# A change to a kernel

A Trainium2 kernel in Tile for eight cores. Each change is traced through the code before it is run; then its result is given, and at the end why.

## The inputs

From the reference program:

~~~python
kernel_name = 'mk_conv_seq_d1_conv_nchw256_4bc06a'
_drawn_inputs = setup_float32
def setup_float32(seed: int = 0):
    np.random.seed(seed)
    _w = jnp.asarray
    def _rec_inputs():
        import jax
        import jax.numpy as jnp
        _gk = jax.random.key(0)
        x = 7.22e-05 + 1 * jax.random.normal(jax.random.fold_in(_gk, 1), (32, 256, 32, 32), jnp.float32)
        return x
    x = _rec_inputs()
    def _L0_conv_setup():
        import jax, jax.numpy as jnp
        import numpy as np
        T_FRAME = 8
        BN_EPS = 1e-05
        def _conv1x1(x_flat, w, b):
            return jnp.einsum('oc,ncp->nop', w, x_flat) + b[None, :, None]
        key = jax.random.key(0)
        ks = jax.random.split(key, 9)
        N, C, H, W = (32, 256, 32, 32)
        scale = 1.0 / np.sqrt(C)
        return {'x': jax.random.normal(ks[0], (N, C, H, W), dtype=jnp.float32), 'w1': jax.random.normal(ks[1], (C, C), dtype=jnp.float32) * scale, 'b1': jax.random.normal(ks[2], (C,), dtype=jnp.float32) * 0.01, 'w2': jax.random.normal(ks[3], (C, C), dtype=jnp.float32) * scale, 'b2': jax.random.normal(ks[4], (C,), dtype=jnp.float32) * 0.01, 'w0': jax.random.normal(ks[5], (C, C), dtype=jnp.float32) * scale, 'b0': jax.random.normal(ks[6], (C,), dtype=jnp.float32) * 0.01, 'gamma': jax.random.normal(ks[7], (C,), dtype=jnp.float32) * 0.1 + 1.0, 'beta': jax.random.normal(ks[8], (C,), dtype=jnp.float32) * 0.01}
    _L0_conv_all = _L0_conv_setup()
    _L0_conv_in = {k: v for k, v in _L0_conv_all.items() if k in ('w1', 'b1', 'w2', 'b2', 'w0', 'b0', 'gamma', 'beta', )}
    del _L0_conv_all
    return {
        "x": x,
        "L0_conv_w1": _L0_conv_in["w1"],
        "L0_conv_b1": _L0_conv_in["b1"],
        "L0_conv_w2": _L0_conv_in["w2"],
        "L0_conv_b2": _L0_conv_in["b2"],
        "L0_conv_w0": _L0_conv_in["w0"],
        "L0_conv_b0": _L0_conv_in["b0"],
        "L0_conv_gamma": _L0_conv_in["gamma"],
        "L0_conv_beta": _L0_conv_in["beta"],
    }
def setup_float32(seed=0):
    import zlib
    import numpy as np
    out = dict(_drawn_inputs(seed))
    spreads = {}
    factors = {'L0_conv_b1': 8.0, 'L0_conv_b2': 8.0, 'L0_conv_b0': 8.0, 'L0_conv_beta': 8.0}
    for name, (base, spread) in spreads.items():
        noise = np.random.default_rng([zlib.crc32(name.encode()), seed]).standard_normal(out[name].shape)
        drawn = base * np.exp(spread * noise) if base else spread * noise
        out[name] = jnp.asarray(drawn.astype(out[name].dtype))
    for name, factor in factors.items():
        out[name] = (out[name] * factor).astype(out[name].dtype)
    return out
def setup_inputs():
    return {k: jnp.asarray(v).astype(jnp.bfloat16) for k, v in setup_float32(0).items()}
~~~

## The kernel

This version passes the check below.

~~~python
import contextlib
from concourse import bass, mybir
from concourse.libnrt import PhysicalAddress, logical_to_physical_core_id
from concourse.kernels.custom_comms.operand import get_peer_info
from concourse.masks import make_identity
BF = mybir.dt.bfloat16
F32 = mybir.dt.float32
F32R = mybir.dt.float32r
ET = mybir.EngineType
ACT = mybir.ActivationFunctionType
ALU = mybir.AluOpType
AX = mybir.AxisListType
P = 128
T = 8
NTOT = 32 * 1024
EPS = 1e-5
GROUP = [list(range(8))]
def input_shard_spec():
    return {"x": (("core_a", "core_b"), None, None, None)}
def route(arm, r):
    there = arm.logical - arm.logical % 8 + r
    p = PhysicalAddress.from_phys(
        logical_to_physical_core_id(there, arm.node_id_4, trn_type="TRN2"), node_id=arm.node_id_4)
    return get_peer_info(arm.pa, p)
def kernel(tc, ins, outs):
    nc = tc.nc
    with contextlib.ExitStack() as es:
        es.enter_context(tc.manual_schedule(engines={ET.PE, ET.Activation, ET.DVE, ET.SP}))
        body(tc, nc, ins, outs, es)
def body(tc, nc, ins, outs, es):
    out = outs[0]
    x = ins["x"]
    xv = x.rearrange("f (c p) y z -> f p c (y z)", p=P)
    keep = es.enter_context(tc.sbuf_pool(name="keep", bufs=1))
    ps = es.enter_context(tc.psum_pool(name="ps", bufs=1))
    pr = tc.sbuf_pool(name="pr", bufs=1, side="right")
    prE = pr.__enter__()
    pss = tc.psum_pool(name="pss", bufs=1, side="right")
    psS = pss.__enter__()
    psx = [tc.psum_pool(name="ps0", bufs=1)]
    psx.append(psx[0].__enter__())
    def S_tile(name):
        return psS.tile([P, 2, 512], F32, name=name, tag="S", bufs=2)
    def S3_tile(name):
        return psx[1].tile([P, 2, 512], F32, name=name, tag="S3", bufs=1)
    def u_tile(name, dt=F32, n=512):
        return ps.tile([P, n], dt, name=name, tag="u", bufs=2)
    turn, wide = [-1], [1]
    def c_tile(name, n=512):
        turn[0] += wide[0]
        if turn[0] % 4 < 2:
            return u_tile(name, n=n)
        return psx[1].tile([P, n], F32, name=name, tag="x", bufs=2)
    w1 = keep.tile([P, 2, 256], BF, name="w1")
    w2 = keep.tile([P, 2, 256], BF, name="w2")
    nc.sync.dma_start(out=w2[:], in_=ins["L0_conv_w2"].rearrange("(o p) c -> p o c", p=P))
    pid = nc.sync.partition_id()
    h = pid % 2
    w0 = keep.tile([P, 2, 256], BF, name="w0")
    xin = keep.tile([P, 2, T, 1024], BF, name="xin")
    vb = keep.tile([2, P], BF, name="vb")
    vecs = keep.tile([4, P], BF, name="vecs")
    def load_half(f, other, eng, h):
        start = 512 - h * 512 if other else h * 512
        eng.dma_start(out=xin[:, :, f, other * 512:(other + 1) * 512], in_=xv[f][:, :, bass.ds(start, 512)])
    def load_x(f):
        load_half(f, 0, nc.sync, h)
        load_half(f, 1, nc.sync, h)
    def row(nm):
        return ins[nm].rearrange("(o p) -> o p", p=P)
    nc.scalar.dma_start(out=w1[:], in_=ins["L0_conv_w1"].rearrange("(o p) c -> p o c", p=P))
    load_x(0)
    nc.sync.dma_start(out=w0[:], in_=ins["L0_conv_w0"].rearrange("(o p) c -> p o c", p=P))
    nc.scalar.dma_start(out=vb[:], in_=row("L0_conv_b1"))
    nc.gpsimd.dma_start(out=vecs[0:2, :], in_=row("L0_conv_gamma"))
    nc.gpsimd.dma_start(out=vecs[2:4, :], in_=row("L0_conv_beta"))
    w0T = keep.tile([P, 2, 256], BF, name="w0T")
    ident = keep.tile([P, P], BF, name="ident")
    make_identity(nc, ident[:])
    p1 = tc.sbuf_pool(name="p1", bufs=1)
    p1e = p1.__enter__()
    junk = p1e.tile([P, 512], BF, name="junk")
    nc.vector.memset(junk[:], 0.0)
    warm = S3_tile("warm")
    def warm_pe(n, cols=512):
        for _ in range(n):
            nc.tensor.matmul(warm[:, 0, 0:cols], lhsT=junk[:, 0:P], rhs=junk[:, 0:cols], start=True, stop=True)
    warm_pe(5)
    warm_pe(1, 256)
    z = keep.tile([P, 2, T, 512], BF, name="z")
    stat = keep.tile([P, 2, 2, T], F32, name="stat")
    nc.gpsimd.memset(stat[:], 0.0)
    pkt = [keep.tile([P, 4, 2], F32, name=f"pkt{hf}") for hf in range(2)]
    nmax = keep.tile([P, 28], F32, name="nmax")
    Lsum = keep.tile([P, 28], F32, name="Lsum")
    Rall = keep.tile([P, 28], F32, name="Rall")
    ones = keep.tile([P, 1], BF, name="ones")
    nc.gpsimd.memset(ones[:], 1.0)
    scr = keep.tile([P, 2], F32, name="scr")
    epst = keep.tile([P, 1], F32, name="epst")
    nc.gpsimd.memset(epst[:], EPS)
    load_x(1)
    load_x(2)
    for o in range(2):
        nc.sync.dma_start_transpose(out=w0T[:, :, o * P:(o + 1) * P], in_=w0[:, o, :])
    for f, o in ((3, 0), (3, 1), (4, 0), (5, 0), (6, 0), (7, 0), (4, 1), (5, 1), (6, 1), (7, 1)):
        load_half(f, o, nc.sync, h)
    m_sb = keep.tile([P, 2, 256], BF, name="m_sb")
    r_sb = keep.tile([P, 2], F32, name="r_sb")
    vcol = keep.tile([P, 4], F32, name="vcol")
    b1c = keep.tile([P, 2], BF, name="b1c")
    attn = [(0, 0)] + [(t - 1, t - 2) for t in range(2, T)]
    a_of = [0, 0] + list(range(1, 7))
    qs, ETs, VT = {}, {}, {}
    late = []
    def q_mm1(i, half, kh, bank, t=slice(0, 512)):
        nc.tensor.matmul(bank, lhsT=m_sb[:, kh, half * P:(half + 1) * P], rhs=xin[:, kh, attn[i][0], t],
                         start=kh == 0, stop=kh == 1)
    def q_mm(i, half, bank):
        for kh in range(2):
            q_mm1(i, half, kh, bank)
    def do_q0():
        q_tiles(0)
        ta, tb = slice(0, P), slice(P, 512)
        qa = [u_tile(f"q0a{half}", n=P)[:] for half in range(2)]
        qb = [S3_tile("q0b0")[:, 0, 0:384], S_tile("q0b1")[:, 0, 0:384]]
        q_mm1(0, 0, 0, qa[0], ta)
        q_mm1(0, 0, 0, qb[0], tb)
        q_mm1(0, 1, 0, qa[1], ta)
        q_mm1(0, 0, 1, qa[0], ta)
        q_mm1(0, 1, 1, qa[1], ta)
        q_mm1(0, 1, 0, qb[1], tb)
        q_mm1(0, 0, 1, qb[0], tb)
        q_mm1(0, 1, 1, qb[1], tb)
        for t, q in ((ta, qa), (tb, qb)):
            nc.vector.tensor_scalar(qs[0][:, 0, t], q[0], r_sb[:, 0:1], None, ALU.add)
            nc.scalar.activation(qs[0][:, 1, t], q[1], ACT.Identity, bias=r_sb[:, 1:2])
    def q_tiles(i):
        qs[i] = p1e.tile([P, 2, 512], BF, name=f"q{i}", tag="q", bufs=5)
        ETs[i] = (prE if i else keep).tile([P, 8, 512], BF, name=f"ET{i}")
    def q_half(i, half):
        if half == 0:
            q_tiles(i)
        bank = c_tile(f"qp{i}_{half}")
        q_mm(i, half, bank[:])
        if half:
            nc.scalar.activation(qs[i][:, half, :], bank[:], ACT.Identity, bias=r_sb[:, half:half + 1])
        else:
            nc.vector.tensor_scalar(qs[i][:, half, :], bank[:], r_sb[:, half:half + 1], None, ALU.add)
    def do_q(i, banks, on_act=False):
        q_tiles(i)
        for half in range(2):
            q_mm(i, half, banks[half])
        if on_act:
            nc.scalar.activation(qs[i][:, 0, :], banks[0], ACT.Identity, bias=r_sb[:, 0:1])
        else:
            nc.vector.tensor_scalar(qs[i][:, 0, :], banks[0], r_sb[:, 0:1], None, ALU.add)
        nc.scalar.activation(qs[i][:, 1, :], banks[1], ACT.Identity, bias=r_sb[:, 1:2])
    def flush():
        while late:
            late.pop(0)()
    def do_S(i, tb, tile=S_tile, between=None):
        f2 = attn[i][1]
        sp = tile(f"sp{i}_{tb}")
        k = i * 4 + tb
        for kh in range(2):
            for n in range(2):
                nc.tensor.matmul(sp[:, n, :], lhsT=qs[i][:, kh, tb * P:(tb + 1) * P],
                                 rhs=xin[:, kh, f2, n * 512:(n + 1) * 512], start=kh == 0, stop=kh == 1)
        nc.vector.tensor_reduce(nmax[:, k:k + 1], sp[:], AX.XY, ALU.max, negate=True)
        if between:
            between()
        flush()
        E = prE.tile([P, 1024], BF, name=f"E{i}_{tb}", tag="E", bufs=12)
        nc.scalar.activation(E[:], sp[:].rearrange("p n t -> p (n t)"), ACT.Exp, bias=nmax[:, k:k + 1],
                             accum_out=Lsum[:, k:k + 1])
        def norm():
            nc.vector.reciprocal(Rall[:, k:k + 1], Lsum[:, k:k + 1])
            if k < 26:
                nc.gpsimd.tensor_scalar(E[:], E[:], Rall[:, k:k + 1], 1.0, ALU.mult, ALU.mult)
            else:
                nc.vector.tensor_scalar(E[:], E[:], Rall[:, k:k + 1], None, ALU.mult)
            def transpose():
                nc.sync.dma_start_transpose(out=ETs[i][:, :, tb * P:(tb + 1) * P], in_=E[:])
            if held is None or k < 4:
                transpose()
            else:
                held.append(transpose)
        late.append(norm)
    held = []
    for f in range(T):
        VT[0, f] = (p1e if f < T - 1 else keep).tile([P, 8, P], BF, name=f"VT0_{f}", tag=f"VT0_{f}" if f < T - 1 else "VTl")
    def V_part(hf, f, kh, bank):
        if kh == 0 and hf:
            if f < 2:
                VT[1, f] = keep.tile([P, 8, P], BF, name=f"VT1_{f}")
            else:
                VT[1, f] = prE.tile([P, 1024], BF, name=f"VT1_{f}", tag="E", bufs=12)[:].rearrange("p (j o) -> p j o", j=8)
        for j in range(4):
            t = slice((kh * 4 + j) * P, (kh * 4 + j + 1) * P)
            for c in range(2):
                nc.tensor.matmul(bank[:, j * P:(j + 1) * P], lhsT=xin[:, c, f, t],
                                 rhs=w0T[:, c, hf * P:(hf + 1) * P], start=c == 0, stop=c == 1)
        def evac(act=kh == 1):
            dst = VT[hf, f][:, kh * 4:(kh + 1) * 4, :].rearrange("p j o -> p (j o)")
            if act:
                nc.scalar.copy(dst, bank)
            else:
                nc.vector.tensor_copy(dst, bank)
        return evac
    zps = {}
    def z_mm(hf, f, bank, js, t=slice(0, 512)):
        for j in js:
            nc.tensor.matmul(bank, lhsT=VT[hf, f][:, j, :], rhs=ETs[a_of[f]][:, j, t], start=j == 0, stop=j == 7)
    def z_stats(hf, f, bank, t=slice(0, 512), sums=None, later=False):
        s = [stat[:, hf, k, f:f + 1] for k in range(2)] if sums is None else sums
        n = t.stop - t.start
        sq = keep.tile([P, n], BF, name=f"sq{hf}_{f}_{n}", tag=f"sq{n}", bufs=1)
        nc.vector.tensor_scalar(z[:, hf, f, t], bank, 1.0, None, ALU.mult, ALU.add, accum_out=s[0])
        def square():
            return nc.scalar.activation(sq[:], bank, ACT.Square, scale=NTOT ** 0.5, accum_out=s[1])
        return square if later else square()
    rows = [slice(0, 256), slice(256, 384), slice(384, 512)]
    def z_last(hf):
        f = order[hf][-1]
        for th, t in enumerate(rows):
            bank = c_tile(f"zl{hf}_{th}", n=t.stop - t.start)[:]
            z_mm(hf, f, bank, range(8), t)
            k = [pkt[hf][:, 1 + th, i:i + 1] for i in range(2)]
            sq = keep.tile([P, t.stop - t.start], BF, name=f"sql{hf}_{th}", tag="sql", bufs=2)
            nc.scalar.activation(sq[:], bank, ACT.Square, scale=NTOT ** 0.5, accum_out=k[1])
            nc.vector.tensor_scalar(z[:, hf, f, t], bank, 1.0, None, ALU.mult, ALU.add, accum_out=k[0])
            if th == 0:
                nc.vector.tensor_reduce(pkt[hf][:, 0, 0:1], stat[:, hf, 0], AX.X, ALU.add)
                nc.vector.tensor_reduce(pkt[hf][:, 0, 1:2], stat[:, hf, 1], AX.X, ALU.add)
        return nc.vector.tensor_copy(scr[:, 1:2], pkt[hf][:, len(rows), 0:1])
    order = [list(range(T)), [2, 3, 4, 5, 6, 7, 0, 1]]
    first = {}
    def prep_first(hf):
        first[hf] = zg, xb = [keep.tile([P, 3, 512], BF, name=f"{n}{hf}", tag=n, bufs=1) for n in ("zg", "xb")]
        f = order[hf][0]
        eng = nc.vector if hf else nc.gpsimd
        eng.tensor_scalar(zg[:], z[:, hf, f:f + 3, :], vcol[:, hf:hf + 1], 1.0, ALU.mult, ALU.mult)
        eng.tensor_scalar(xb[:], xin[:, hf, f:f + 3, 0:512], vcol[:, 2 + hf:3 + hf], 1.0, ALU.add, ALU.mult)
    vp = u_tile("vp", BF, 1024)
    nc.tensor.transpose(vp[:, 0:2], vb[:], ident[0:2, 0:2])
    nc.vector.tensor_copy(b1c[:], vp[:, 0:2])
    mp = [S_tile(f"mp{mh}") for mh in range(2)]
    for mh in range(2):
        for oh in range(2):
            nc.tensor.matmul(mp[mh][:, 0, 0:256], lhsT=w1[:, oh, mh * P:(mh + 1) * P], rhs=w2[:, oh, :],
                             start=oh == 0, stop=oh == 1)
    nc.vector.tensor_scalar(m_sb[:, 0, :], mp[0][:, 0, 0:256], 1.0 / 16, None, ALU.mult)
    nc.scalar.activation(m_sb[:, 1, :], mp[1][:, 0, 0:256], ACT.Identity, scale=1.0 / 16)
    rp = u_tile("rp")
    for mh in range(2):
        for oh in range(2):
            nc.tensor.matmul(rp[:, mh:mh + 1], lhsT=w2[:, oh, mh * P:(mh + 1) * P], rhs=b1c[:, oh:oh + 1],
                             start=oh == 0, stop=oh == 1)
    nc.vector.tensor_scalar(r_sb[:], rp[:, 0:2], 1.0 / 16, None, ALU.mult)
    do_q0()
    def prep_vecs():
        wp = c_tile("wp")[:].bitcast(BF)
        nc.tensor.transpose(wp[:, 0:4], vecs[:], ident[0:4, 0:4])
        nc.scalar.copy(vcol[:], wp[:, 0:4])
    def give_V(cc, sem, tiles):
        for arm in tc.SwitchCoreId([ET.Pool], n=256):
            i = route(arm, arm.logical % 8 ^ 1)
            for v in tiles:
                cc.remote_dma(v[:, 4:8, :], v[:, 0:4, :], remote_sem=sem, pid=i.peer_pid,
                              routing_id=i.peer_routing_id, dma_engine_mask=i.peer_dma_mask)
            cc.wait_inc(sem, bin(i.peer_dma_mask).count("1") * len(tiles), acquire=[v[:, 4:8, :] for v in tiles])
    def exchange():
        nonlocal held
        tiles = [VT[0, f] for f in range(T)]
        with tc.collective(replica_groups=GROUP, shared_outs=[v[:, 4:8, :] for v in tiles], sems=1, stream=2) as cc:
            give_V(cc, cc.sems[0], tiles)
        for transpose in held:
            transpose()
        held = None
    do_S(0, 0, S_tile)
    def q1():
        flush()
        do_q(1, [u_tile("q1a")[:], u_tile("q1b")[:]])
    do_S(0, 1, S_tile, between=q1)
    do_S(0, 2, S3_tile)
    do_S(0, 3, S_tile)
    do_q(2, [u_tile("q2a")[:], u_tile("q2b")[:]])
    do_S(1, 0, S_tile)
    do_S(1, 1, S3_tile)
    def swap_psx(n, four):
        psx[0].__exit__(None, None, None)
        psx[:] = [tc.psum_pool(name=f"ps{n}", bufs=1)]
        psx.append(psx[0].__enter__())
        turn[0], wide[0] = -1 if four else 0, four
    swap_psx(1, 1)
    def V0(f):
        V_part(0, f, 0, c_tile(f"v0_{f}")[:])(f % 2 == 1)
    def q(i):
        return [lambda: q_half(i, 0), lambda: q_half(i, 1)]
    def z0(f):
        def part(k):
            if k == 0:
                zps[f] = c_tile(f"z0_{f}")[:]
            z_mm(0, f, zps[f], range(2 * k, 2 * k + 2))
            if k == 3:
                z_stats(0, f, zps[f])
        return [lambda k=k: part(k) for k in range(4)]
    work = {6: [lambda: V0(0), lambda: V0(1)], 7: [lambda: V0(2), lambda: V0(3)],
            8: [lambda: V0(4), lambda: V0(5), lambda: V0(6)], 9: [lambda: V0(7)] + q(3), 10: q(4)}
    zs = [z0(f) for f in range(T - 1)]
    zq = q(5) + q(6) + zs[0] + zs[1] + zs[2] + zs[3] + zs[4] + zs[5] + zs[6]
    for u in range(11, 28):
        work[u] = [zq.pop(0) for _ in range(2 if u < 13 or u in (13, 16, 19) else 1)]
    work[12].append(prep_vecs)
    for u in range(6, 28):
        if u == 13:
            swap_psx(2, 0)
        tile = S3_tile if u >= 13 and u % 3 == 2 else S_tile
        first_S = u == 7
        if first_S:
            do_S(u // 4, u % 4, tile)
        for w in work[u]:
            w()
        if not first_S:
            do_S(u // 4, u % 4, tile)
        if u == 9:
            exchange()
    while len(zq) > 8:
        zq.pop(0)()
    flush()
    nc.scalar.activation(scr[:, 0:1], ones[:], ACT.Sqrt)
    swap_psx(3, 1)
    turn[0] = 1
    while zq:
        zq.pop(0)()
    prep_first(0)
    pss.__exit__(None, None, None)
    psy = es.enter_context(tc.psum_pool(name="psy", bufs=1, side="right"))
    def y_tile(name, n=512):
        return psy.tile([P, n], F32, name=name, tag="y", bufs=4)
    p1.__exit__(None, None, None)
    tail = es.enter_context(tc.sbuf_pool(name="tail", bufs=1))
    recv = [tail.tile([P, 8 - 1, T, 512], BF, name="recv0")]
    gath = [keep.tile([P, 32, 2], F32, name=f"gath{hf}") for hf in range(2)]
    def V1(f):
        return [V_part(1, f, kh, y_tile(f"v1_{f}_{kh}")[:]) for kh in range(2)]
    z_last(0)
    own_V = [V_part(1, f, 0, y_tile(f"v1_{f}_0")[:]) for f in order[1][0:4]]
    own_V[0](False)
    own_V[1](True)
    def z1(f):
        bank = c_tile(f"z1_{f}")[:]
        z_mm(1, f, bank, range(8))
        return lambda later=False: z_stats(1, f, bank, later=later)
    sm = [keep.tile([P, 10], F32, name=f"sm{hf}") for hf in range(2)]
    def chain(hf, between=None):
        st, nvar, rstd, a, b, mg, nb = sm[hf][:, 0:2], *(sm[hf][:, 2 + i:3 + i] for i in range(6))
        g, be = vcol[:, hf:hf + 1], vcol[:, 2 + hf:3 + hf]
        zg, xb = first[hf]
        zo = [z[:, hf, f, :] for f in order[hf][0:3]]
        nc.vector.tensor_reduce(st, gath[hf][:].rearrange("p r k -> p k r"), AX.X, ALU.add)
        nc.vector.scalar_tensor_tensor(nvar, st[:, 0:1], st[:, 0:1], st[:, 1:2], ALU.mult, ALU.subtract)
        nc.vector.scalar_tensor_tensor(mg, st[:, 0:1], 1.0 / NTOT, g, ALU.mult, ALU.mult)
        nc.vector.tensor_scalar(nvar, nvar, 0.0, None, ALU.min)
        nc.scalar.activation(rstd, nvar, ACT.Sqrt, scale=-1.0 / (NTOT * NTOT), bias=epst[:])
        if between:
            between()
        for k in range(2):
            nc.vector.tensor_scalar(zg[:, k, :], zg[:, k, :], mg, None, ALU.subtract)
        nc.vector.reciprocal(rstd, rstd)
        nc.scalar.activation(zg[:, 1, :], zg[:, 1, :], ACT.Identity, scale=rstd)
        nc.vector.scalar_tensor_tensor(nb, mg, -1.0, rstd, ALU.mult, ALU.mult)
        nc.vector.scalar_tensor_tensor(zo[0], zg[:, 0, :], rstd, xb[:, 0, :], ALU.mult, ALU.add)
        nc.scalar.activation(zg[:, 2, :], zg[:, 2, :], ACT.Identity, bias=nb, scale=rstd)
        nc.vector.tensor_tensor(a, g, rstd, ALU.mult)
        nc.vector.tensor_tensor(b, nb, be, ALU.add)
        nc.vector.tensor_tensor(zo[1], zg[:, 1, :], xb[:, 1, :], ALU.add)
        f = order[hf][3]
        nc.vector.tensor_scalar(z[:, hf, f, :], z[:, hf, f, :], a, b, ALU.mult, ALU.add)
        nc.vector.tensor_tensor(zo[2], zg[:, 2, :], xb[:, 2, :], ALU.add)
        add_x(hf, f)
        return a, b
    def add_x(hf, f):
        nc.vector.tensor_tensor(z[:, hf, f, :], z[:, hf, f, :], xin[:, hf, f, 0:512], ALU.add)
    def scale_z(hf, f, a, b):
        nc.scalar.activation(z[:, hf, f, :], z[:, hf, f, :], ACT.Identity, bias=b, scale=a)
    ov = out.rearrange("(v t) (h p) y x -> v h p t (y x)", v=4, h=2)
    n_sem = 17
    def broadcast(cc, sems, hf):
        inc = cc.remote_dma_broadcast_einops(gath[hf][:].rearrange("p (r a) k -> p r (a k)", a=4),
                                             pkt[hf][:].rearrange("p a k -> p (a k)"), remote_sem=sems[15],
                                             repeat="R p f -> S p R f")
        cc.wait_inc(sems[15], inc, acquire=[gath[hf][:]])
    pairs = [[slice(o[2 * k], o[2 * k] + 2) for k in range(4)] for o in order]
    def halves(p):
        return [slice(p.start, p.start + 1), slice(p.start + 1, p.stop)]
    def stores(cc, sems, hf, hold=None, given=()):
        parts = halves(pairs[hf][0]) + pairs[hf][1:]
        for arm in tc.SwitchCoreId([ET.Pool, ET.SP], n=256):
            r = arm.logical % 8
            pair = route(arm, r ^ 1)
            n_in = bin(pair.peer_dma_mask).count("1") * len(given)
            for v in given:
                cc.remote_dma(v[:, 4:8, :], v[:, 0:4, :], remote_sem=sems[17], local_sem=sems[18], pid=pair.peer_pid,
                              routing_id=pair.peer_routing_id, dma_engine_mask=pair.peer_dma_mask)
            if given:
                cc.wait_inc(sems[17], n_in, acquire=[v[:, 4:8, :] for v in given])
            if r == 0:
                cc.wait_entry_barrier(synchronizes=[])
                def send(dst, src):
                    return nc.sync.dma_start(out=dst, in_=src)
                def store(s, fs, hf=hf):
                    src = recv[hf][:, s - 1, fs] if s else z[:, hf, fs]
                    return send(ov[s // 2, hf][:, fs, (s % 2) * 512:(s % 2) * 512 + 512], src)
                behind = [(s, pairs[0][-1]) for s in range(2, 8)]
                def store2(s, fs):
                    if fs.stop - fs.start > 1:
                        for r in (s, s + 1):
                            if hf or (r, fs) not in behind:
                                store(r, fs)
                    else:
                        send(ov[s // 2, hf][:, fs.start].rearrange("p (r a) -> p r a", r=2),
                             recv[hf][:, s - 1:s + 1, fs.start])
                own = halves(pairs[hf][0]) + halves(pairs[hf][1])
                if hf:
                    for n, (s, fs) in enumerate(behind):
                        one = store(s, fs, 0)
                        if n == 0:
                            tc.add_manual_dep(one.ins, hold.ins.name, mybir.DependencyInfo(
                                mybir.DependencyClass.Sync, mybir.DependencyReason.DATA), reason="behind the sums")
                        if n > 3:
                            store(0, own.pop(0))
                for fs in own:
                    store(0, fs)
                for k, fs in enumerate(parts):
                    cc.wait_inc(sems[k], 16 * 3, acquire=[recv[hf][:, 0:3, fs]])
                    if hf or (1, fs) not in behind:
                        store(1, fs)
                    store2(2, fs)
                    if k == 0:
                        store(0, parts[3])
                        store(0, halves(parts[4])[0])
                    if k == 1:
                        store(0, halves(parts[4])[1])
                        fs = pairs[hf][0]
                    for s in (4, 6) if k else ():
                        cc.wait_inc(sems[s // 2 * 5 - 5 + k], 8 * 2, acquire=[recv[hf][:, s - 1:s + 1, fs]])
                        store2(s, fs)
            else:
                i = route(arm, 0)
                far = [(k + 1, fs) for k, fs in enumerate(pairs[hf])]
                for k, fs in far if r > 3 else enumerate(parts):
                    cc.remote_dma(recv[hf][:, r - 1, fs], z[:, hf, fs], remote_sem=sems[max(r // 2 - 1, 0) * 5 + k],
                                  pid=i.peer_pid, routing_id=i.peer_routing_id, dma_engine_mask=i.peer_dma_mask)
            if given:
                cc.wait_inc(sems[18], n_in, acquire_for_writing=[v[:, 0:4, :] for v in given], block_collective=True)
    o1 = order[1]
    with tc.collective(replica_groups=GROUP, shared_outs=[gath[0][:], recv[0][:]] + [VT[1, f][:, 4:8, :] for f in o1[0:4]], sems=2 * n_sem + 2) as cc:
        broadcast(cc, cc.sems[n_sem:], 0)
        give_V(cc, cc.sems[2 * n_sem - 1], [VT[1, f] for f in o1[0:2]])
        own_V[2](True)
        given = [VT[1, f] for f in o1[2:4]]
        s0 = z1(o1[0])
        a, b = chain(0, lambda: own_V[3](True))
        s1, v4 = z1(o1[1]), V1(o1[4])
        for f in range(4, T):
            scale_z(0, f, a, b)
        add_x(0, 4)
        add_x(0, 5)
        s0 = s0(True)
        add_x(0, 6)
        v4[0](False)
        add_x(0, 7)
        s0()
        v4[1]()
        s1()
        stores(cc, cc.sems[n_sem:], 0, given=given)
    for k in range(2, T - 2):
        z1(o1[k])()
        if k + 3 < T:
            for ev in V1(o1[k + 3]):
                ev()
    prep_first(1)
    pr.__exit__(None, None, None)
    tail1 = es.enter_context(tc.sbuf_pool(name="tail1", bufs=1, side="right"))
    recv.append(tail1.tile([P, 8 - 1, T, 512], BF, name="recv1"))
    with tc.collective(replica_groups=GROUP, shared_outs=[gath[1][:]] + [recv[1][:]], sems=n_sem, stream=1) as cc:
        z1(o1[T - 2])()
        hold = z_last(1)
        broadcast(cc, cc.sems, 1)
        a, b = chain(1)
        for f in o1[4:]:
            scale_z(1, f, a, b)
            add_x(1, f)
        stores(cc, cc.sems, 1, hold)
    psx[0].__exit__(None, None, None)
~~~

## The check

Each version is built for the chip and then run in the instruction-level simulator with its race detector on. The run must end, and the outputs must be finite and agree with the reference within bounds. A version can fail by a data race, a semaphore race, a deadlock, NaN or inf, wrong values, a read of memory that it has not written, or a refusal by the build. The simulator fills memory that was never written with NaN and refuses most reads of bytes that still belong to an earlier tile. Tile gives a tile its slot at its first write; tiles of one tag take their slots in the order in which the code first writes them, while other ready work may be reordered; a deadlock over slots is found when the kernel is built. The race detector takes semaphore waits and drains, with what follows from them, as order. Queue order serves between TensorE's matmuls and transposes, except in the row-tile case below; on another engine it does not order a compute instruction's write after an earlier compute instruction's read, whatever the distance. It also counts as data races, when nothing orders them, two engines on one PSUM bank and 32-partition quadrant, reads included; two matmuls from different row tiles of one tiling mode into one bank and quadrant; and two Pool instructions in which different Q7 cores both read or both write the same 16 partitions, the cores being counted from each operand's start partition. A wait on an engine's compute instruction covers its earlier compute instructions. Most reads of SBUF or PSUM bytes last written under another tensor's name are refused, padding included.

## Change 1, to the kernel above

~~~diff
--- before.py
+++ after.py
@@ -395,7 +395,7 @@
     pairs = [[slice(o[2 * k], o[2 * k] + 2) for k in range(4)] for o in order]
     def halves(p):
         return [slice(p.start, p.start + 1), slice(p.start + 1, p.stop)]
-    def stores(cc, sems, hf, hold=None, given=()):
+    def stores(cc, sems, hf, hold=None, given=(), sent=None):
         parts = halves(pairs[hf][0]) + pairs[hf][1:]
         for arm in tc.SwitchCoreId([ET.Pool, ET.SP], n=256):
             r = arm.logical % 8
@@ -450,10 +450,19 @@
             else:
                 i = route(arm, 0)
                 far = [(k + 1, fs) for k, fs in enumerate(pairs[hf])]
-                for k, fs in far if r > 3 else enumerate(parts):
+                mine = far if r > 3 else list(enumerate(parts))
+                done = dict(local_sem=sems[18]) if hf == 0 else {}
+                for k, fs in mine:
                     cc.remote_dma(recv[hf][:, r - 1, fs], z[:, hf, fs], remote_sem=sems[max(r // 2 - 1, 0) * 5 + k],
-                                  pid=i.peer_pid, routing_id=i.peer_routing_id, dma_engine_mask=i.peer_dma_mask)
-            if given:
+                                  pid=i.peer_pid, routing_id=i.peer_routing_id, dma_engine_mask=i.peer_dma_mask, **done)
+                n_out = bin(i.peer_dma_mask).count("1")
+                if hf == 0:
+                    cc.wait_inc(sems[18], n_in + n_out * (len(mine) - 1),
+                                acquire_for_writing=[v[:, 0:4, :] for v in given] + [z[:, 0, fs] for k, fs in mine[:-1]])
+                else:
+                    cc0, sem0 = sent
+                    cc0.wait_inc(sem0, n_out, acquire_for_writing=[z[:, 0, parts[-1]]], block_collective=True)
+            if hf == 0 and r == 0:
                 cc.wait_inc(sems[18], n_in, acquire_for_writing=[v[:, 0:4, :] for v in given], block_collective=True)
     o1 = order[1]
     with tc.collective(replica_groups=GROUP, shared_outs=[gath[0][:], recv[0][:]] + [VT[1, f][:, 4:8, :] for f in o1[0:4]], sems=2 * n_sem + 2) as cc:
@@ -476,6 +485,7 @@
         v4[1]()
         s1()
         stores(cc, cc.sems[n_sem:], 0, given=given)
+        sent = cc, cc.sems[n_sem + 18]
     for k in range(2, T - 2):
         z1(o1[k])()
         if k + 3 < T:
@@ -493,5 +503,5 @@
         for f in o1[4:]:
             scale_z(1, f, a, b)
             add_x(1, f)
-        stores(cc, cc.sems, 1, hold)
+        stores(cc, cc.sems, 1, hold, sent=sent)
     psx[0].__exit__(None, None, None)
~~~

### Trace

1. The diff, hunk by hunk.
   - `stores` gains the parameter `sent=None`.
   - The send list becomes `mine`, with the same pairs as before.
   - With `hf == 0`, each send of `z[:, 0, fs]` also carries `local_sem=sems[18]`.
   - A new wait on `sems[18]` for `n_in + n_out * (len(mine) - 1)` appears on cores 1 to 7 in the first collective.
   - With `hf == 1`, a wait `cc0.wait_inc(sem0, n_out, ...)` on the first collective's semaphore appears in the second.
   - The old final wait on `sems[18]` is kept for core 0 only.
   - `sent = cc, cc.sems[n_sem + 18]` is recorded, and passed to the second call.
   No tile, pool, PSUM bank or engine operand changes.

2. Semaphore indices. The first call passes `cc.sems[n_sem:]` with `n_sem = 17`, so `sems[18]` is entry 35. The collective asks for `2 * n_sem + 2` = 36, so entry 35 is the last one. `cc.sems[n_sem + 18]` is also 35, so `sem0` names the same semaphore. The other users of the range are `sems[15]` (entry 32), `cc.sems[2 * n_sem - 1]` (entry 33), `sems[17]` (entry 34) and data semaphores `sems[0..14]`. None collides with 35. In bounds.

3. The send list. `pairs[0]` is slices 0:2, 2:4, 4:6, 6:8, and `parts` is 0:1, 1:2, 2:4, 4:6, 6:8. For r = 1, 2, 3, `mine` has 5 entries; for r = 4 to 7, `far` has 4 with k = 1 to 4. The remote semaphore index `max(r // 2 - 1, 0) * 5 + k` is unchanged. Core 0 still receives what it waits for: `16 * 3` from cores 1 to 3, and `8 * 2` from each later pair. These constants also give the engine counts: `n_out` is 16 for r up to 3 and 8 for r above 3.

4. Who increments `sems[18]` on one core, taking r = 1. The two `given` transfers run first in program order: `cc.remote_dma(v[:, 4:8, :], v[:, 0:4, :], remote_sem=sems[17], local_sem=sems[18], ...)`. Its pair is core 0, the same peer as `route(arm, 0)`, so each adds 16 and `n_in` = 32. The five sends of z add 16 each, in all 80. The final total is 112. For r = 4, the z sends add 4 × 8 = 32 on top of that core's `n_in`.

5. What the first wait asks for. At r = 1 it is 32 + 16 × 4 = 96, out of 112. At r = 4 it is `n_in` + 24, out of `n_in` + 32. It therefore stands for the two V transfers and every z send but the last: `acquire_for_writing=[v[:, 0:4, :] for v in given] + [z[:, 0, fs] for k, fs in mine[:-1]]`.

6. Can the last send's increments reach that count in place of an earlier one's? The loop `for k, fs in mine:` issues all the sends, the last included, and the wait comes after the loop. No wait stands between the fourth and fifth sends. So the fifth, z[:, 0, 6:8], is in flight while the wait is pending, and it increments the same semaphore.

7. Does completion order rescue it? The Trainium skill's DMA page says engines finish independently, that an intermediate value does not tell which bytes have landed, and that two DMAs in flight on one semaphore can let a wait pass before the earlier has landed. A strongly ordered increment orders only within one SDMA engine. By hand at r = 1, seven transfers give each of 16 engines 7 increments. Thirteen engines finished give 91; a fourteenth at 5 gives 96; the last two may stand at 0, with shares of the V transfers unread. The wait passes, and the acquire of `v[:, 0:4, :]` is then false. Nothing in the printed lines closes this. It holds on each of cores 1 to 7.

8. Was this so before? The old wait `cc.wait_inc(sems[18], n_in, ...)` asked for the whole sum of the only two incrementers, since the z sends had no `local_sem`. A full total cannot be met by the wrong subset. The other waits, such as `sems[k]` at `16 * 3` and `give_V`'s `len(tiles)` multiple, ask for full totals as well. The partial count is new with this diff.

9. Core 0's kept wait: `if hf == 0 and r == 0` with `n_in`. Core 0 takes the branch `if r == 0`, issues no z sends, and its `sems[18]` receives only the two V transfers. Total equals the wait. This one holds.

10. The second half. In the second call `cc0.wait_inc(sem0, n_out, ...)` asks for the remaining 16 or 8, making the total complete if the counting is cumulative. It uses `cc` of a collective whose `with` block has ended, and the first collective on cores 1 to 7 no longer has `block_collective=True` on this semaphore. Whether the end of the collective clears or reuses entry 35 is in code not printed; no finding rests on it.

11. The region named there: with `hf == 1`, `parts[-1]` comes from `pairs[1]`, whose last is `slice(0, 2)`, so the acquire names z[:, 0, 0:2], though the outstanding send reads z[:, 0, 6:8]. Does any later line write z[:, 0, 6:8]? After the first collective, `z1`, `chain(1)`, `scale_z(1, ...)` and `add_x(1, ...)` all write z[:, 1]. `z` lives in `keep`. So the wrong region overwrites nothing; it is a mislabel and gives no data race by itself.

12. Are the V sources rewritten after the early pass? `given` are VT[1, 4] and VT[1, 5], in the tag E slots of `prE`. They are read by `z1` later, and the pool is closed by `pr.__exit__` before `recv1` takes the right side, so writes there could meet a late read. This is possible only on an unlucky schedule, and comes after the semaphore finding.

13. Weighing. The first collective's wait on entry 35 can be satisfied by different sets of increments on every schedule, because the last send is always issued ahead of it unordered. That is certain for a detector that follows increments. The stale-source overwrite and the unknowns of step 10 come later and depend on more. The forecast is a semaphore race at the `sems[18]` wait.

Verdict before the run: it fails with a semaphore race (chance of passing: 7 in 100).

### Result

The version failed with a semaphore race.

~~~text
concourse.bass_interp.WorkerRaceCondition: Worker process crashed during simulation: 6 (exit code 1), 7 (exit code 1), 8 (exit code 1)
Worker 6 raised bass_rust.SemaphoreRace: Pool (I-11388) waits for semaphore $101 collective_0_88 >= 184, which can be met by Pool (I-4047) (incremented it to 144), Pool (I-4048) (incremented it to 160), Pool (I-4050) (incremented it to 168), Pool (I-4051) (incremented it to 176), Pool (I-4052) (incremented it to 184) and also by Pool (I-4047) (incremented it to 144), Pool (I-4048) (incremented it to 160), Pool (I-4050) (incremented it to 168), Pool (I-4051) (incremented it to 176), Pool (I-4052) (incremented it to 184), Pool (I-4053) (incremented it to 192): on hardware the wait may pass after [cut]
(The other workers' errors are in this exception's `raised`, and on stderr.)
~~~

## Why change 1 failed

Another version passed the same check. Against the failing version:

~~~diff
--- before.py
+++ after.py
@@ -451,21 +451,18 @@
                 i = route(arm, 0)
                 far = [(k + 1, fs) for k, fs in enumerate(pairs[hf])]
                 mine = far if r > 3 else list(enumerate(parts))
-                done = dict(local_sem=sems[18]) if hf == 0 else {}
+                done = dict(local_sem=sems[19]) if hf == 0 else {}
                 for k, fs in mine:
                     cc.remote_dma(recv[hf][:, r - 1, fs], z[:, hf, fs], remote_sem=sems[max(r // 2 - 1, 0) * 5 + k],
                                   pid=i.peer_pid, routing_id=i.peer_routing_id, dma_engine_mask=i.peer_dma_mask, **done)
-                n_out = bin(i.peer_dma_mask).count("1")
-                if hf == 0:
-                    cc.wait_inc(sems[18], n_in + n_out * (len(mine) - 1),
-                                acquire_for_writing=[v[:, 0:4, :] for v in given] + [z[:, 0, fs] for k, fs in mine[:-1]])
-                else:
+                if hf:
                     cc0, sem0 = sent
-                    cc0.wait_inc(sem0, n_out, acquire_for_writing=[z[:, 0, parts[-1]]], block_collective=True)
-            if hf == 0 and r == 0:
+                    cc0.wait_inc(sem0, bin(i.peer_dma_mask).count("1") * len(mine),
+                                 acquire_for_writing=[z[:, 0, fs] for k, fs in mine], block_collective=True)
+            if given:
                 cc.wait_inc(sems[18], n_in, acquire_for_writing=[v[:, 0:4, :] for v in given], block_collective=True)
     o1 = order[1]
-    with tc.collective(replica_groups=GROUP, shared_outs=[gath[0][:], recv[0][:]] + [VT[1, f][:, 4:8, :] for f in o1[0:4]], sems=2 * n_sem + 2) as cc:
+    with tc.collective(replica_groups=GROUP, shared_outs=[gath[0][:], recv[0][:]] + [VT[1, f][:, 4:8, :] for f in o1[0:4]], sems=2 * n_sem + 3) as cc:
         broadcast(cc, cc.sems[n_sem:], 0)
         give_V(cc, cc.sems[2 * n_sem - 1], [VT[1, f] for f in o1[0:2]])
         own_V[2](True)
@@ -485,7 +482,7 @@
         v4[1]()
         s1()
         stores(cc, cc.sems[n_sem:], 0, given=given)
-        sent = cc, cc.sems[n_sem + 18]
+        sent = cc, cc.sems[n_sem + 19]
     for k in range(2, T - 2):
         z1(o1[k])()
         if k + 3 < T:
~~~

On cores with r from 1 to 7, `sems[18]` was raised by two `given` sends (`local_sem=sems[18]`) and by every z send (`**done`). The wait asked for `n_in + n_out * (len(mine) - 1)`, one send short, though the loop had already issued them all. The deciding rule is in the message and the DMA page: a count that different increments can meet does not say which transfers finished.

The message shows it. I-4047 and I-4048 add 16 each (to 144 and 160), so the count began at 128. I-4050 to I-4053 add 8 each, to 168, 176, 184 and 192. The wait wants 184 = 128 + 32 + 3 × 8, while I-4053 can add too. By default `cc.wait_inc` only declares the count, and with `acquire_for_writing` later writes of the named buffers wait for it. I-11388 is a later Pool instruction that carries this wait; the message does not say which line it comes from.

The repair moves the z sends to `sems[19]`, waits there for all `len(mine)`, restores the `n_in` wait under `if given:`, and adds a semaphore. Both counts are then full totals, which cures it.

On a chip the wait could pass early, but no printed line on cores 1 to 7 rewrites `z[:, 0]` or those V halves afterwards, so only the checker objects (not run).

The trace in hindsight. Step 12 is wrong to call an overwrite of the V sources possible. Steps 6 and 7 decided it: the last send is issued before a wait that counts one send less. Recounted: r = 1 wants 96 of 112, and 13 × 7 + 5 = 96; r = 4 wants 56 of 64, matching 184 and 192 above a base of 128. The message bears out 16 for each V send and 8 for each z send of a core with r above 3; the 16 that step 3 gives for r up to 3 rests on the code's `16 * 3`. Step 10 left semaphore reuse open; the base of 128 shows an earlier count, whose source the message does not name.

Step 11's mislabel is gone from the passing version, which acquires every slice in `mine`. Step 12's possible overwrite has no later writer in print: six VT tiles fit the 12 `tag="E"` slots, and `recv1` is filled only on core 0, whose `n_in` wait is for a full total. The passing version also restores that blocking `n_in` wait.

To carry over. When a change adds sends to a semaphore, compare each wait with the total of all increments already issued; a wait for part of the total, with the remaining sends in flight and their increments not ordered after the counted ones, can be met by the wrong ones.
